# A change to a kernel

A Trainium2 kernel in raw Bass. Each change is traced through the code before it is run; then its result is given, and at the end why.

## The inputs

From the reference program:

~~~python
kernel_name = 'mk_seq_preln_d2_jaxref_r8_16e28b'
~~~

The reference program's inputs, by name, type and shape:

~~~text
L0_attn_x: float32 [32, 256, 128]
L0_attn_w_in: float32 [384, 128]
L0_attn_b_in: float32 [384]
L0_attn_w_out: float32 [128, 128]
L0_attn_b_out: float32 [128]
L0_ffn_W_base: float32 [128, 128]
L0_ffn_b_base: float32 [128]
L0_ffn_Wd1: float32 [8, 128, 32]
L0_ffn_bd1: float32 [8, 32]
L0_ffn_Wd2: float32 [8, 32, 128]
L0_ffn_bd2: float32 [8, 128]
L0_ffn_Wa_down: float32 [8, 128, 64]
L0_ffn_ba_down: float32 [8, 64]
L0_ffn_Wa_up: float32 [8, 64, 128]
L0_ffn_ba_up: float32 [8, 128]
L1_attn_W_attn: float32 [128, 384]
L1_attn_W_proj: float32 [128, 128]
L1_ffn_W_r: float32 [128, 128]
L1_ffn_W_k: float32 [128, 128]
L1_ffn_W_v: float32 [128, 128]
L1_ffn_mu_r: float32 [128]
L1_ffn_mu_k: float32 [128]
~~~

## The kernel

This version passes the check below. Parts that the changes do not touch are left out, as marked.

~~~python
import concourse.bass as bass
from concourse import mybir
from contextlib import ExitStack
F32, BF16, U32 = mybir.dt.float32, mybir.dt.bfloat16, mybir.dt.uint32
ALU, ACT, AX = mybir.AluOpType, mybir.ActivationFunctionType, mybir.AxisListType
NB, T, D = 32, 256, 128
P = 128
NT = T // P
H, HD = 16, 8
NPART = 3
KROWS = NPART * NPART * HD
MROWS = NPART
NBUF = 3
EPS = 1e-5
class Seq:
# ... lines 16 to 21 left out
    def times(self, n, more=0):
        value = self.const * n + more
        return value if self.turn is None else self.turn * (self.per_turn * n) + value
def live(b):
    return b.turn is not None or 0 <= b.const < NB
def begun(b):
    return b.turn is not None or b.const >= 0
def upto(b, per=1, more=None):
    if b.turn is None and b.const >= NB:
        b, more = Seq(NB - 1), None
    return b.times(per, per if more is None else more)
# ... lines 33 to 35 left out
def run_steps(eng, step, first, last, behind=2, ahead=3, nbuf=NBUF):
# ... lines 37 to 44 left out
def attention(nc, name, x_sb, x_loaded, w, causal):
# ... lines 46 to 51 left out
    for region in range(2):
        for ab in range(2):
            for kt in range(NT):
                if causal and kt == 1:
                    b_chunks.append((region, ab, kt, range(4), P))
                else:
                    b_chunks += [(region, ab, kt, range(2), 0), (region, ab, kt, range(2, 4), 0)]
                group_last.append(len(b_chunks) - 1)
# ... lines 60 to 65 stand in the diff
        a_slots[c * 3 // 4 if not causal else c * 5 // 6].append(c)
    pv_slots, pv_tail = [[] for _ in range(NBC)], []
# ... lines 68 to 73 stand in the diff
            return ctx.enter_context(nc.sbuf_tensor(f"{name}_{nm}", shape, dt))
        def sem(nm):
            return ctx.enter_context(nc.semaphore(f"{name}_{nm}"))
# ... lines 77 to 79 left out
        rstd = sb("rstd", [P, NBUF, NT])
        xn = sb("xn", [P, NBUF, NT, D])
        xnT = sb("xnT", [P, NBUF, T])
# ... lines 83 to 89 stand in the diff
        negmax = sb("negmax", [P, NBUF, NT, H])
        mresid = sb("mresid", [P, NT, H])
        mparts = sb("mparts", [P, NBUF, NT, NPART, H], BF16)
# ... lines 93 to 99 stand in the diff
        bank_a = [bank("a0"), bank("a1")]
        bank_b = [bank("b0"), bank("b1")]
        bank_o = [bank("o0"), bank("o1")]
        m0, m1 = bank("m0"), bank("m1")
        maxT_ps = m1[0:NPART * H, 0:T // 2].bitcast(BF16)
        stats_done, meanvar_done, vareps_done, rstd_done, xn_done = map(
            sem, ("stats_done", "meanvar_done", "vareps_done", "rstd_done", "xn_done"))
# ... lines 107 to 113 stand in the diff
        b_scored, exp_done, probs_ready = sem("b_scored"), sem("exp_done"), sem("probs_ready")
# ... lines 115 to 127 stand in the diff
        def _(sp):
            def step(s, r):
                b, n = s + 2, (r + 2) % NBUF
                if live(b):
                    sp.wait_ge(parts_ready, upto(b))
                    sp.sem_inc(apart, 1)
# ... lines 134 to 145 stand in the diff
                    sp.sem_inc(apart, 1)
                    dst = qstack[KROWS:KROWS + MROWS, n, :].rearrange("p (h t) -> p h t", h=H)
                    sp.dma_start(dst, maxT[:, n, :]).then_inc(maxrow_loaded, 16)
            sp.wait_ge(consts_set, 4)
            run_steps(sp, step, -2, NB - 2)
        @block.gpsimd
        def _(pool):
            nc.gpsimd.memset(kstack[64:P, :, :], 1.0).then_inc(consts_set, 1)
            pool.wait_ge(consts_set, 1)
# ... lines 155 to 161 stand in the diff
                pool.wait_ge(exp_done, upto(b, NBC, c + 1))
                pool.sem_inc(apart, 1)
                n = len(groups)
# ... lines 165 to 168 left out
            def split(s, r):
                b, n = s + 2, (r + 2) % NBUF
                if not live(b):
                    return
                if causal:
                    for i in range(2):
# ... lines 175 to 202 stand in the diff
                    pool.wait_ge(meanvar_done, upto(b, NT))
                    pool.sem_inc(apart, 1)
                    nc.gpsimd.tensor_scalar(vareps[:, n, :], meanvar[:, n, :, 1], EPS, None, ALU.add).then_inc(vareps_done, 1)
                    pool.wait_ge(vareps_done, b.times(1, 1))
                    pool.sem_inc(apart, 1)
                    nc.gpsimd.tensor_tensor(rstd[:, n, :], vareps[:, n, :], w["neghalf"][:, 0:NT], ALU.pow)\
                        .then_inc(rstd_done, 1)
            def split_max(s, r):
# ... lines 211 to 214 left out
                pool.sem_inc(apart, 1)
                m = [mparts[:, n, :, i, :] for i in range(NPART)]
                src = negmax[:, n, :, :]
                nc.gpsimd.tensor_copy(m[0], src).then_inc(msplit_step, 1)
                pool.wait_ge(msplit_step, b.times(3, 1))
                pool.sem_inc(apart, 1)
                nc.gpsimd.tensor_tensor(mresid[:, :, :], src, m[0], ALU.subtract).then_inc(msplit_step, 1)
                pool.wait_ge(msplit_step, b.times(3, 2))
                pool.sem_inc(apart, 1)
                nc.gpsimd.tensor_copy(m[1], mresid[:, :, :]).then_inc(msplit_step, 1)
                pool.wait_ge(msplit_step, b.times(3, 3))
                pool.sem_inc(apart, 1)
                nc.gpsimd.tensor_tensor(m[2], mresid[:, :, :], m[1], ALU.subtract).then_inc(mparts_ready, 1)
            def step(s, r):
                for c in range(NBC):
                    if causal and live(s):
# ... lines 231 to 238 stand in the diff
                        split_max(s, r)
            run_steps(pool, step, -3, NB)
        @block.scalar
        def _(act):
            def move_out(b, n, region):
                if live(b):
                    act.wait_ge(pv_done, upto(b, NG, (region + 1) * NG // 2))
                    nc.scalar.activation(outT[:, n, region * T:(region + 1) * T], bank_o[region][:, 0:T],
                                         ACT.Copy).then_inc(out_moved, 1)
            def step(s, r):
                move_out(s - 1, (r - 1) % NBUF, 1)
                b, n = s + 2, (r + 2) % NBUF
                if live(b):
                    act.wait_ge(xnT_in_m0, upto(b))
                    nc.scalar.activation(xnT[:, n, :], m0[:, 0:T], ACT.Copy).then_inc(xnT_ready, 1)
                for c in range(NBC):
                    if live(s):
# ... lines 256 to 258 left out
                        else:
                            if begun(s - 1):
# ... lines 261 to 263 left out
                    if c == 2 and live(b) and not causal:
                        act.wait_ge(q_in_m1, upto(b))
                        nc.scalar.activation(qk[:, n, 0, :], m1[:, 0:T], ACT.Identity, bias=w["bq_scaled"][:, :],
# ... lines 267 to 278 stand in the diff
                if live(b):
                    act.wait_ge(maxT_in_m1, upto(b))
                    nc.scalar.activation(maxT[:, n, :], maxT_ps, ACT.Copy).then_inc(maxT_ready, 1)
            run_steps(act, step, -2, NB)
        @block.vector
        def _(dve):
# ... lines 285 to 292 left out
            def spread(s, r):
                b, n = s + 3, r
                if live(b):
# ... lines 296 to 299 left out
                    dve.sem_inc(apart, 1)
                    for t in range(NT):
                        nc.vector.bn_aggr(meanvar[:, n, t, :], stats[:, n, t, :]).then_inc(meanvar_done, 1)
            def centre(s, r):
                b, n = s + 3, r
                if live(b):
# ... lines 306 to 308 left out
                    for t in range(NT):
                        nc.vector.tensor_scalar(xn[:, n, t, :], x_sb[:, bass.ds(b.times(T, t * P), P)],
                                                meanvar[:, n, t, 0:1], rstd[:, n, t:t + 1],
                                                ALU.subtract, ALU.mult).then_inc(xn_done, 1)
            def rope(s, r, i):
                b = s + 2
                if live(b) and causal:
                    dve.wait_ge((q_in_m1, k_in_m0)[i], upto(b))
                    if begun(b - 1):
                        dve.wait_ge(qk_ready, upto(b - 1, 2))
                    nc.vector.tensor_tensor(roped[:, i, :, :], (m1, m0)[i][:, :].rearrange("p (a t) -> p a t", a=2),
                                            w["rope"][:, i, :, :], ALU.mult).then_inc(qk_moved, 1)
            def value(s, r):
                b, n = s + 2, (r + 2) % NBUF
                if live(b) and not causal:
                    dve.wait_ge(v_in_psum, upto(b))
                    for t in range(NT):
                        dst = strided_pairs(vpad[:, n, t, :].rearrange("p (g u) -> p g u", u=64))
                        src = m0[:, t * P:(t + 1) * P].rearrange("p (g a d) -> p g a d", a=2, d=HD)
                        bias = w["bv"][:, :].rearrange("p (g a d) -> p g a d", a=2, d=HD)
                        nc.vector.tensor_tensor(dst, src, bias, ALU.add).then_inc(v_ready, 1)
            def invert(s, r):
# ... lines 331 to 337 stand in the diff
                    dve.wait_ge(y_in_psum, upto(b))
                    tile = x_sb[:, bass.ds(b.times(T), T)]
                    nc.vector.tensor_tensor(tile, m1[:, 0:T], tile, ALU.add).then_inc(x_updated, 1)
            def step(s, r):
                b, n = s + 1, (r + 1) % NBUF
                for c in range(NA):
                    if c == 3:
                        rope(s, r, 0)
                    if c == 4:
# ... lines 347 to 354 stand in the diff
                update(s, r)
                centre(s, r)
            dve.wait_ge(consts_set, 4)
# ... lines 358 to 361 left out
        def _(pe):
            def score_a(b, n, c):
                if not live(b):
                    return
                if c == 0:
                    pe.wait_ge(stacks_loaded, upto(b, 16 * NSTACK))
# ... lines 368 to 376 left out
                    nc.tensor.matmul(masked, w["ident_bf"][:, :], w["mask"][:, 0:len(heads), :],
                                     start=True, stop=False, skip_group_check=True)
                for i, h in enumerate(heads):
                    last = nc.tensor.matmul(
# ... lines 381 to 384 left out
                last.then_inc(a_scored, 1)
            def score_b(b, n, c):
# ... lines 387 to 390 left out
                region, ab, kt, groups, q0 = b_chunks[c]
# ... lines 392 to 397 left out
                for i, j in enumerate(groups):
                    h = region * 8 + j * 2 + ab
                    last = nc.tensor.matmul(
# ... lines 401 to 403 left out
                last.then_inc(b_scored, 1)
            def weigh(b, n, g):
# ... lines 406 to 409 left out
                region, ab, kt, groups, q0 = b_chunks[group_last[g]]
                if g % (NG // 2) == 0:
                    if begun(b - 1):
                        pe.wait_ge(out_moved, upto(b - 1, 2, region + 1))
                pe.wait_ge(probs_ready, upto(b, NBC, group_last[g] + 1))
                nq = T - q0
                for j in range(4):
                    h = region * 8 + j * 2 + ab
                    c = next(c for c in range(NBC) if b_chunks[c][:3] == (region, ab, kt) and j in b_chunks[c][3])
                    i = j - b_chunks[c][3][0]
                    last = nc.tensor.matmul(
                        bank_o[region][32 * j:32 * j + 32, q0:T],
# ... lines 422 to 424 left out
                last.then_inc(pv_done, 1)
            def transpose_x(s, r):
                b, n = s + 2, (r + 2) % NBUF
# ... lines 428 to 434 stand in the diff
                        last = nc.tensor.transpose(m0[:, t * P:(t + 1) * P], xn[:, n, t, :], w["ident"][:, :])
                    last.then_inc(xnT_in_m0, 1)
            def project_q(s, r):
                b, n = s + 2, (r + 2) % NBUF
                if live(b):
                    pe.wait_ge(xnT_ready, upto(b))
                    if begun(s - 2):
                        pe.wait_ge(x_updated, upto(s - 2))
                    if begun(s):
# ... lines 444 to 447 left out
            def project_k(s, r):
                b, n = s + 2, (r + 2) % NBUF
                if live(b) and causal:
                    nc.tensor.matmul(m0[:, 0:T], w["wk"][:, :], xnT[:, n, :], start=True, stop=True)
                    nc.tensor.matmul(m0[:, T:2 * T], w["wkrot"][:, :], xnT[:, n, :],
                                     start=True, stop=True).then_inc(k_in_m0, 1)
            def project_v(s, r):
                b, n = s + 2, (r + 2) % NBUF
                if live(b):
                    if causal:
                        pe.wait_ge(qk_moved, upto(b, 2))
                    for t in range(NT):
# ... lines 460 to 472 stand in the diff
                    pe.wait_ge(normed, upto(b))
                    pe.wait_ge(qk_moved if causal else qk_ready, upto(s + 2, 2))
                    for t in range(NT):
                        for region in range(2):
                            last = nc.tensor.matmul(
                                m1[:, t * P:(t + 1) * P],
                                outTn[:, n, region * T + t * P:region * T + (t + 1) * P],
                                w["wo"][:, region, :], start=(region == 0), stop=(region == 1))
                    last.then_inc(y_in_psum, 1)
            def transpose_max(s, r):
                b, n = s + 1, (r + 1) % NBUF
                if live(b):
                    if begun(s - 1):
                        pe.wait_ge(x_updated, upto(s - 1))
                    pe.wait_ge(qk_moved if causal else qk_ready, upto(s + 2, 2))
                    pe.wait_ge(mparts_ready, upto(b))
                    pe.sem_inc(apart, 1)
                    for t in range(NT):
                        last = nc.tensor.transpose(
                            maxT_ps[:, t * P:(t + 1) * P],
                            mparts[:, n, t, :, :].rearrange("p a h -> p (a h)"), w["ident_bf"][:, :])
                    last.then_inc(maxT_in_m1, 1)
            def step(s, r):
                for g in pv_tail:
                    weigh(s - 1, (r - 1) % NBUF, g)
                for c in range(NBC):
                    if c == 0:
                        transpose_x(s, r)
                    if c == 2:
                        project_q(s, r)
                    if c == 3:
# ... lines 504 to 512 stand in the diff
                    score_b(s, r, c)
                    for g in pv_slots[c]:
                        weigh(s, r, g)
                transpose_max(s, r)
            pe.wait_ge(consts_set, 4)
            run_steps(pe, step, -2, NB)
def expert_ffn(nc, x_sb, w, wa_down, ba_down, wa_up, ba_up):
# ... lines 520 to 524 left out
    with ctx:
        def sb(nm, shape, dt=F32):
            return ctx.enter_context(nc.sbuf_tensor(f"f0_{nm}", shape, dt))
        def sem(nm):
            return ctx.enter_context(nc.semaphore(f"f0_{nm}"))
# ... lines 530 to 550 left out
        stats_done, meanvar_done, vareps_done, rstd_done, xn_done = map(
            sem, ("stats_done", "meanvar_done", "vareps_done", "rstd_done", "xn_done"))
        xnT_in_psum, xnT_ready, h_in_psum, h_biased, h_ready = map(
            sem, ("xnT_in_psum", "xnT_ready", "h_in_psum", "h_biased", "h_ready"))
        moments_in_psum, moments_weighed, loss_in_psum, loss_moved, best_found, expert_known = map(
            sem, ("moments_in_psum", "moments_weighed", "loss_in_psum", "loss_moved", "best_found",
                  "expert_known"))
        down_in_psum, hid_ready, y_in_psum, x_updated, consts_set = map(
            sem, ("down_in_psum", "hid_ready", "y_in_psum", "x_updated", "consts_set"))
        adapter_loaded = [sem(f"adapter_loaded{n}") for n in range(NBF)]
        base_loaded, apart = sem("base_loaded"), sem("apart")
# ... lines 562 to 566 left out
        def _(sp):
            for n in range(NBF):
                sp.dma_start(wu_sel[R + 1:R + 2, n, :], w["b_base_dram"]).then_inc(base_loaded, 16)
            sp.wait_ge(base_loaded, 16 * NBF)
            def step(s, n):
                if not live(s):
                    return
                sp.wait_ge(expert_known, upto(s))
                sp.sem_inc(apart, 1)
                if begun(s - NBF):
                    sp.wait_ge(y_in_psum, upto(s - NBF))
                    sp.sem_inc(apart, 1)
                e = sp.value_load(best_at[0:1, n, 0:1], min_val=0, max_val=E - 1)
                sp.dma_start(wd_sel[:, n, :], wa_down[bass.ds(e * D, D), :]).then_inc(adapter_loaded[n], 16)
                sp.dma_start(bd_sel[:, n, :], ba_down[bass.ds(e * R, R), :]).then_inc(adapter_loaded[n], 16)
                sp.dma_start(wu_sel[0:R, n, :], wa_up[bass.ds(e * R, R), :]).then_inc(adapter_loaded[n], 16)
                sp.dma_start(wu_sel[R:R + 1, n, :], ba_up[bass.ds(e, 1), :]).then_inc(adapter_loaded[n], 16)
            steps(sp, step, 0, NB - 1)
        @block.gpsimd
        def _(pool):
            nc.gpsimd.memset(hx[:, :, :, OC:OC + 1], 1.0).then_inc(consts_set, 1)
            pool.wait_ge(consts_set, 1)
            nc.gpsimd.memset(hidT[R:R + 2, :, :], 1.0).then_inc(consts_set, 1)
            def step(s, n):
                b, n = s + 2, (n + 2) % NBF
                if live(b):
                    pool.wait_ge(meanvar_done, upto(b, NT))
                    pool.sem_inc(apart, 1)
# ... lines 595 to 597 left out
                    nc.gpsimd.tensor_tensor(rstd[:, n, :], vareps[:, n, :], w["neghalf"][:, 0:NT], ALU.pow)\
# ... lines 599 to 601 left out
        def _(act):
            def step(s, r):
# ... lines 604 to 614 left out
                if live(b):
# ... lines 616 to 618 left out
                    for t in range(NT):
                        ap = hx[:, n, t, 0:P]
                        dims = [list(x) for x in ap.ap]
                        dst = bass.AP(ap.tensor, ap.offset, [dims[0], [H1C, 2], dims[1]])
                        nc.scalar.activation(dst, hpre[:, n, t, :].rearrange("p (g h) -> p g h", g=2),
                                             ACT.Relu).then_inc(h_ready, 1)
            act.wait_ge(consts_set, NCONST)
            steps(act, step, -1, NB + 1)
        @block.vector
        def _(dve):
            def norm(s, r):
                b, n = s + 2, (r + 2) % NBF
                if live(b):
# ... lines 632 to 635 left out
                    dve.sem_inc(apart, 1)
                    for t in range(NT):
                        nc.vector.bn_aggr(meanvar[:, n, t, :], stats[:, n, t, :]).then_inc(meanvar_done, 1)
            def centre(s, r):
                b, n = s + 2, (r + 2) % NBF
                if live(b):
# ... lines 642 to 644 left out
                    for t in range(NT):
                        nc.vector.tensor_scalar(hx[:, n, t, XC:XC + D], x_sb[:, bass.ds(b.times(T, t * P), P)],
                                                meanvar[:, n, t, 0:1], rstd[:, n, t:t + 1],
                                                ALU.subtract, ALU.mult).then_inc(xn_done, 1)
# ... lines 649 to 681 left out
        def _(pe):
            def step(s, r):
                b, n = s + 1, (r + 1) % NBF
                if live(b):
# ... lines 686 to 688 left out
                    for t in range(NT):
                        last = nc.tensor.transpose(ps_x[:, t * P:(t + 1) * P], hx[:, n, t, XC:XC + D],
# ... lines 691 to 699 left out
                if live(s):
# ... lines 701 to 703 left out
                    for g in range(2):
                        for t in range(NT):
                            last = nc.tensor.matmul(
# ... lines 707 to 709 left out
                if live(s + 1):
                    pe.wait_ge(xnT_ready, upto(s + 1))
                    pe.wait_ge(h_biased, upto(s))
                    for t in range(NT):
                        last = nc.tensor.matmul(ps_h[:, t * 2 * P:(t + 1) * 2 * P],
# ... lines 715 to 717 left out
                if live(b):
# ... lines 719 to 721 left out
                    for t in range(NT):
                        nc.tensor.matmul(ps_y[:, t * P:(t + 1) * P], xnT[:, m, t * P:(t + 1) * P],
                                         w["w_base"][:, :], start=True, stop=False)
                        last = nc.tensor.matmul(ps_y[:, t * P:(t + 1) * P], hidT[:, m, t * P:(t + 1) * P],
# ... lines 726 to 736 left out
                    nc.tensor.matmul(ps_l[0:1, 0:E], w["ones"][0:1, 0:1], w["neg_bias_loss"][:, :],
                                     start=False, stop=True).then_inc(loss_in_psum, 1)
            pe.wait_ge(consts_set, NCONST)
            steps(pe, step, -1, NB + 1)
def channel_mix(nc, x_sb, w, out):
    ctx = ExitStack()
    with ctx:
        def sb(nm, shape, dt=F32):
            return ctx.enter_context(nc.sbuf_tensor(f"f1_{nm}", shape, dt))
        def sem(nm):
            return ctx.enter_context(nc.semaphore(f"f1_{nm}"))
# ... lines 748 to 768 left out
        v_in_psum, gated_ready, result_ready, stored, consts_set = map(
            sem, ("v_in_psum", "gated_ready", "result_ready", "stored", "consts_set"))
        apart = sem("apart")
# ... lines 772 to 776 left out
        def _(sp):
            def step(s, r):
                b = s - 1
                if live(b):
                    sp.wait_ge(result_ready, upto(b))
                    sp.sem_inc(apart, 1)
                    src = x_sb[:, bass.ds(b.times(T), T)].rearrange("p (t d) -> p t d", t=NT)
                    sp.dma_start(out_v[:, bass.ds(b.times(NT), NT), :], src).then_inc(stored, 16)
            steps(sp, step, 1, NB)
            sp.wait_ge(stored, 16 * NB)
        @block.gpsimd
        def _(pool):
            nc.gpsimd.memset(xnT[:, :, 0:1], 0.0).then_inc(consts_set, 1)
            def step(s, r):
# ... lines 791 to 796 left out
                if live(b):
                    pool.wait_ge(meanvar_done, upto(b, NT))
                    pool.sem_inc(apart, 1)
# ... lines 800 to 802 left out
                    nc.gpsimd.tensor_tensor(rstd[:, n, :], vareps[:, n, :], w["neghalf"][:, 0:NT], ALU.pow)\
# ... lines 804 to 806 left out
        def _(act):
            def step(s, r):
                b, n = s + 1, (r + 1) % NBUF
                if live(b):
                    act.wait_ge(xnT_in_psum, upto(b))
                    nc.scalar.activation(xnT[:, n, 1:1 + T], ps_x[:, 0:T], ACT.Copy).then_inc(xnT_ready, 1)
# ... lines 813 to 820 left out
            act.wait_ge(consts_set, 1)
            steps(act, step, -1, NB)
        @block.vector
        def _(dve):
            def step(s, r):
                b, n = s + 2, (r + 2) % NBUF
                if live(b):
# ... lines 828 to 831 left out
                    dve.sem_inc(apart, 1)
# ... lines 833 to 841 left out
                if live(b):
                    dve.wait_ge(delta_ready, upto(b))
                    for i, mu in enumerate(("mu_r", "mu_k")):
                        nc.vector.scalar_tensor_tensor(out=mixed[:, n, i, :], in0=delta[:, n, :],
                                                       scalar=w[mu][:, :], in1=xnT[:, n, 0:T],
                                                       op0=ALU.mult, op1=ALU.add).then_inc(mixed_ready, 1)
                b, n = s + 2, (r + 2) % NBUF
                if live(b):
                    dve.wait_ge(rstd_done, upto(b))
                    for t in range(NT):
                        nc.vector.tensor_scalar(xn[:, n, t, :], x_sb[:, bass.ds(b.times(T, t * P), P)],
                                                meanvar[:, n, t, 0:1], rstd[:, n, t:t + 1],
                                                ALU.subtract, ALU.mult).then_inc(xn_done, 1)
                b, n = s - 1, (r - 1) % NBUF
                if live(b):
                    dve.wait_ge(gated_ready, upto(b))
                    tile = x_sb[:, bass.ds(b.times(T), T)]
                    nc.vector.scalar_tensor_tensor(out=tile, in0=gated[:, n, :], scalar=0.5, in1=tile,
                                                   op0=ALU.mult, op1=ALU.add).then_inc(result_ready, 1)
            steps(dve, step, -2, NB)
        @block.tensor
        def _(pe):
            def step(s, r):
                b, n = s + 1, (r + 1) % NBUF
                if live(b):
# ... lines 867 to 869 left out
                    for t in range(NT):
                        last = nc.tensor.transpose(ps_x[:, t * P:(t + 1) * P], xn[:, n, t, :], w["ident"][:, :])
                    last.then_inc(xnT_in_psum, 1)
                if live(s):
# ... lines 874 to 880 left out
                    for t in range(NT):
                        last = nc.tensor.matmul(ps_r[:, t * P:(t + 1) * P], mixed[:, r, 0, t * P:(t + 1) * P],
                                                w["w_rT"][:, :], start=True, stop=True)
                    last.then_inc(r_in_psum, 1)
                b, n = s - 1, (r - 1) % NBUF
                if live(b):
# ... lines 887 to 889 left out
                    for t in range(NT):
                        last = nc.tensor.matmul(ps_v[:, t * P:(t + 1) * P], k_act[:, n, t * P:(t + 1) * P],
                                                w["w_vT"][:, :], start=True, stop=True)
                    last.then_inc(v_in_psum, 1)
            pe.wait_ge(consts_set, 1)
            steps(pe, step, -1, NB)
def transformer_kernel(nc, a, out):
    E, HE = 8, 32
    ctx = ExitStack()
    with ctx:
        def sb(nm, shape, dt=F32):
            return ctx.enter_context(nc.sbuf_tensor(nm, shape, dt))
        x_sb = sb("x_sb", [P, NB * NT * D])
        x_loaded = ctx.enter_context(nc.semaphore("x_loaded"))
        w = {nm: sb(nm, shape) for nm, shape in (
            ("l0_wq", [P, P]), ("l0_wk", [P, P]), ("l0_wv", [P, P]), ("l0_wo", [P, 2, P]),
# ... lines 906 to 912 stand in the diff
            ("w_rT", [P, P]), ("w_kT", [P, P]), ("w_vT", [P, P]), ("mu_r", [P, 1]), ("mu_k", [P, 1]))}
        w["ident_bf"] = sb("ident_bf", [P, P], BF16)
        w["mask"] = sb("mask", [P, 4, P], BF16)
# ... lines 916 to 920 left out
        with inner:
# ... lines 922 to 925 left out
            loaded, squared, products, tables = (inner.enter_context(nc.semaphore(nm)) for nm in
# ... lines 927 to 929 left out
            for nm in ("l0_bv", "bd1"):
                row = a[nm + "_row"]
                n = row.shape[1]
                dst = w[nm]
# ... lines 934 to 939 left out
            first = NBUF * NT
            @block.sync
            def _(sp):
                for dst, src in loads[0::2]:
                    sp.dma_start(dst, src).then_inc(loaded, 16)
                sp.dma_start(x_t[:, 0:first, :], x_v[:, 0:first, :]).then_inc(x_loaded, 16)
                sp.dma_start(x_t[:, first:, :], x_v[:, first:, :]).then_inc(x_loaded, 16)
            @block.scalar
            def _(act):
                for dst, src in loads[1::2]:
                    act.dma_start(dst, src).then_inc(loaded, 16)
            @block.vector
            def _(dve):
# ... lines 953 to 955 left out
                nc.vector.tensor_copy(w["ident_bf"][:, :], w["ident"][:, :])
                for i in range(4):
                    nc.vector.tensor_copy(w["mask"][:, i, :], w["mask_f"][:, :])
# ... lines 959 to 963 left out
                for g in range(2):
                    gram, cross, ones = ((0, P, 2 * P), (P + 1, 0, P))[g]
# ... lines 966 to 968 left out
                    nc.vector.tensor_tensor(w2b2[:, g, :], ps[2][:, g * E:(g + 1) * E], w["expert_of"][:, g, :],
                                            ALU.mult).then_inc(tables, 1)
# ... lines 971 to 974 left out
                    nc.vector.tensor_scalar(mw[:, g, ones:ones + 1], w2b2_sum[:, g:g + 1], 2.0, None, ALU.mult)
            @block.tensor
            def _(pe):
                pe.wait_ge(loaded, 16 * len(loads))
                for g in range(2):
                    w2T = w["wd2T"][:, g * P:(g + 1) * P]
                    nc.tensor.matmul(ps[g][:, 0:P], w2T, w2T, start=True, stop=True)
                    nc.tensor.matmul(ps[2][:, g * E:(g + 1) * E], w2T, w["bd2T"][:, :], start=True, stop=True)
# ... lines 983 to 989 stand in the diff
        expert_ffn(nc, x_sb, w, a["wa_down"], a["ba_down"], a["wa_up"], a["ba_up"])
        attention(nc, "a1", x_sb, None, shared | {nm[3:]: w[nm] for nm in w if nm.startswith("l1_")}, causal=True)
        channel_mix(nc, x_sb, w, out)
def kernel(**inputs):
    import numpy as np
    import concourse.bacc as _bacc
    from concourse.bass_utils import run_bass_kernel_spmd as _run
    i = {k: np.asarray(v) for k, v in inputs.items()}
    E, HE = 8, 32
# ... lines 999 to 1008 stand in the diff
        "l0_wq": w_in[0:P][dh].T, "l0_wk": w_in[P:2 * P][dh].T, "l0_wv": w_in[2 * P:].T,
        "l0_wo": padded_out(i["L0_attn_w_out"].T, i["L0_attn_b_out"]),
        "l0_bq": i["L0_attn_b_in"][0:P][dh][:, None], "l0_bk": i["L0_attn_b_in"][P:2 * P][dh][:, None],
# ... lines 1012 to 1015 left out
        "wd1": i["L0_ffn_Wd1"].transpose(1, 0, 2).reshape(D, E * HE),
        "wd2": i["L0_ffn_Wd2"].reshape(2, P, D).transpose(1, 0, 2),
        "wd2T": i["L0_ffn_Wd2"].reshape(E * HE, D).T, "bd2T": i["L0_ffn_bd2"].T,
# ... lines 1019 to 1021 left out
    inv = (1.0 / 10000.0 ** (np.arange(0, HD, 2, dtype=np.float32) / HD)).astype(np.float32)
    freqs = np.arange(T, dtype=np.float32)[:, None] * inv[None, :]
    emb = np.concatenate([freqs, freqs], axis=-1).T
    sign = np.where(np.arange(HD) < HD // 2, -1.0, 1.0)[:, None]
    table = np.stack([np.cos(emb), np.sin(emb) * sign], axis=1).astype(np.float32)
# ... lines 1027 to 1038 stand in the diff
    arr |= {k: v.astype(np.float32) for k, v in consts.items()}
    names = list(arr)
    arr |= {"x": i["L0_attn_x"].reshape(NB * T, D), "l0_bv_row": i["L0_attn_b_in"][None, 2 * P:],
            "bd1_row": i["L0_ffn_bd1"].reshape(1, E * HE), "b_base": i["L0_ffn_b_base"][None, :],
            "wa_down": i["L0_ffn_Wa_down"].reshape(E * D, 64), "ba_down": i["L0_ffn_ba_down"].reshape(E * 64, 1),
            "wa_up": i["L0_ffn_Wa_up"].reshape(E * 64, D), "ba_up": i["L0_ffn_ba_up"]}
    nc = _bacc.Bacc("TRN2", target_bir_lowering=False, num_devices=1)
    arrays, aps = {}, {"_names": names}
    for name, v in arr.items():
        v = np.ascontiguousarray(v)
# ... lines 1049 to 1054 left out
~~~

## The check

Each version is built for the chip and then run in the instruction-level simulator with its race detector on. The run must end, and the outputs must be finite and agree with the reference within bounds. A version can fail by a data race, a semaphore race, a deadlock, NaN or inf, wrong values, a read of memory that it has not written, or a refusal by the build. The simulator fills memory that was never written with NaN and refuses most reads of bytes that still belong to an earlier tile.

## Change 1, to the kernel above

~~~diff
--- before.py
+++ after.py
@@ -60,6 +60,7 @@
     NA, NBC, NG = len(a_chunks), len(b_chunks), len(group_last)
     NP = 6 if causal else 8
     assert NBC % NP == 0 and NA % 2 == 0 and NBC % 2 == 0
+    ROUND_SLOT = 4 if causal else 3
     group_of = [next(g for g in range(NG) if group_last[g] >= c) for c in range(NBC)]
     a_slots = [[] for _ in range(NBC)]
     for c in range(NA):
@@ -68,6 +69,7 @@
     for g in range(NG):
         at = group_last[g] + 3
         (pv_slots[at] if at < NBC else pv_tail).append(g)
+    scratch = nc.dram_tensor(f"{name}_scratch", (NBUF, 3 * NPART - 1, P, T), BF16).ap()
     ctx = ExitStack()
     with ctx:
         def sb(nm, shape, dt=F32):
@@ -83,7 +85,7 @@
         qk = sb("qk", [P, NBUF, 2, T])
         roped = sb("roped", [P, 2, 2, T]) if causal else None
         resid = sb("resid", [P, 2, T])
-        parts = sb("parts", [P, NBUF, NPART, 2, T], BF16)
+        parts = sb("parts", [P, NBUF, 2 * NPART, T], BF16)
         qstack = sb("qstack", [P, NBUF, H * T], BF16)
         kstack = sb("kstack", [P, NBUF, H * T], BF16)
         vpad = sb("vpad", [P, NBUF, NT, H * 32])
@@ -93,7 +95,8 @@
         maxT = sb("maxT", [NPART * H, NBUF, T], BF16)
         probs = sb("probs", [P, NP, 2 * T])
         outT = sb("outT", [P, NBUF, 2 * T])
-        recip = sb("recip", [P, NBUF, 2 * T])
+        recip = sb("recip", [P, NBUF, NT * H])
+        recip16 = sb("recip16", [P, 2 * NT, P])
         outTn = sb("outTn", [P, NBUF, 2 * T])
         def bank(nm):
             return ctx.enter_context(nc.psum_tensor(f"{name}_{nm}", [P, 512], F32))
@@ -107,7 +110,8 @@
         xnT_in_m0, xnT_ready = sem("xnT_in_m0"), sem("xnT_ready")
         q_in_m1, k_in_m0, qk_moved, qk_ready = sem("q_in_m1"), sem("k_in_m0"), sem("qk_moved"), sem("qk_ready")
         v_in_psum, v_ready = sem("v_in_psum"), sem("v_ready")
-        split_step, parts_ready, stacks_loaded = sem("split_step"), sem("parts_ready"), sem("stacks_loaded")
+        part_rounded, part_taken, parts_ready, stacks_loaded = map(
+            sem, ("part_rounded", "part_taken", "parts_ready", "stacks_loaded"))
         a_scored, a_maxed = sem("a_scored"), sem("a_maxed")
         msplit_step, mparts_ready, maxT_in_m1, maxT_ready, maxrow_loaded = map(
             sem, ("msplit_step", "mparts_ready", "maxT_in_m1", "maxT_ready", "maxrow_loaded"))
@@ -115,13 +119,19 @@
         if not causal:
             probs_ready = exp_done
         pv_done, out_moved = sem("pv_done"), sem("out_moved")
-        den_in_m0, recip_done, normed = sem("den_in_m0"), sem("recip_done"), sem("normed")
+        recip_spread = sem("recip_spread")
+        den_in_m0, recip_done, recip_in_m0, normed = map(sem, ("den_in_m0", "recip_done", "recip_in_m0", "normed"))
         y_in_psum, x_updated, consts_set = sem("y_in_psum"), sem("x_updated"), sem("consts_set")
+        def stack_rows(n, which):
+            ap = scratch[n, which * NPART, :, :]
+            return bass.AP(ap.tensor, ap.offset,
+                           [[which * P * T, NPART], [H * T, NPART * HD], [1, H * T]])
         def strided_pairs(pairs):
             ap = pairs[:, :, 0:HD]
             dims = [list(x) for x in ap.ap]
-            return bass.AP(ap.tensor, ap.offset, [dims[0], dims[1], [40, 2], dims[2]])
-        NSTACK = 2 * NPART * NPART
+            return bass.AP(ap.tensor, ap.offset, [dims[0], dims[1], [48, 2], dims[2]])
+        parts_stored = sem("parts_stored")
+        NSTACK = 2
         apart = sem("apart")
         block = ctx.enter_context(nc.Block())
         @block.sync
@@ -134,12 +144,12 @@
                     if begun(b - NBUF):
                         sp.wait_ge(b_scored, upto(b - NBUF, NBC))
                         sp.sem_inc(apart, 1)
-                    for i in range(NPART):
-                        for j in range(NPART):
-                            rows = slice((NPART * i + j) * HD, (NPART * i + j + 1) * HD)
-                            for stack, which, part in ((qstack, 0, i), (kstack, 1, j)):
-                                dst = stack[rows, n, :].rearrange("d (h t) -> d h t", h=H)
-                                sp.dma_start(dst, parts[:, n, part, which, :]).then_inc(stacks_loaded, 16)
+                    for slot, first, count in ((0, 0, 2 * NPART), (2 * NPART, NPART, NPART - 1)):
+                        sp.dma_start(scratch[n, slot:slot + count, :, :].rearrange("a p t -> p a t"),
+                                     parts[:, n, first:first + count, :]).then_inc(parts_stored, 16)
+                    sp.wait_ge(parts_stored, b.times(32, 32))
+                    sp.dma_start(qstack[0:KROWS, n, :], stack_rows(n, 0)).then_inc(stacks_loaded, 16)
+                    sp.dma_start(kstack[0:KROWS, n, :], stack_rows(n, 1)).then_inc(stacks_loaded, 16)
                 b, n = s + 1, (r + 1) % NBUF
                 if live(b):
                     sp.wait_ge(maxT_ready, upto(b))
@@ -155,7 +165,7 @@
             nc.gpsimd.memset(vpad[:, :, :, :], 0.0).then_inc(consts_set, 1)
             pool.wait_ge(consts_set, 2)
             pairs = vpad[:, :, :, :].rearrange("p n t (g u) -> p (n t) g u", u=64)
-            nc.gpsimd.memset(pairs[:, :, :, 16:24], 1.0).then_inc(consts_set, 1)
+            nc.gpsimd.memset(pairs[:, :, :, 8:16], 1.0).then_inc(consts_set, 1)
             nc.gpsimd.memset(pairs[:, :, :, 56:64], 1.0).then_inc(consts_set, 1)
             def mask(b, c):
                 region, ab, kt, groups, q0 = b_chunks[c]
@@ -175,28 +185,11 @@
                         pool.wait_ge(qk_moved, upto(b, 2, i + 1))
                         nc.gpsimd.tensor_tensor(qk[:, n, i, :], roped[:, i, 0, :], roped[:, i, 1, :], ALU.add)\
                             .then_inc(qk_ready, 1)
-                pool.wait_ge(qk_ready, upto(b, 2))
-                pool.sem_inc(apart, 1)
-                if begun(b - NBUF):
-                    pool.wait_ge(stacks_loaded, upto(b - NBUF, 16 * NSTACK))
-                    pool.sem_inc(apart, 1)
-                src, p = qk[:, n, :, :], [parts[:, n, i, :, :] for i in range(NPART)]
-                nc.gpsimd.tensor_copy(p[0], src).then_inc(split_step, 1)
-                pool.wait_ge(split_step, b.times(3, 1))
-                pool.sem_inc(apart, 1)
-                nc.gpsimd.tensor_tensor(resid[:, :, :], src, p[0], ALU.subtract).then_inc(split_step, 1)
-                pool.wait_ge(split_step, b.times(3, 2))
-                pool.sem_inc(apart, 1)
-                nc.gpsimd.tensor_copy(p[1], resid[:, :, :]).then_inc(split_step, 1)
-                pool.wait_ge(split_step, b.times(3, 3))
-                pool.sem_inc(apart, 1)
+                src, p = qk[:, n, :, :], [parts[:, n, i::NPART, :] for i in range(NPART)]
+                pool.wait_ge(part_rounded, upto(b, 2, 1))
+                nc.gpsimd.tensor_tensor(resid[:, :, :], src, p[0], ALU.subtract).then_inc(part_taken, 1)
+                pool.wait_ge(part_rounded, upto(b, 2))
                 nc.gpsimd.tensor_tensor(p[2], resid[:, :, :], p[1], ALU.subtract).then_inc(parts_ready, 1)
-            def normalise(s, r):
-                b, n = s - 1, (r - 1) % NBUF
-                if live(b):
-                    pool.wait_ge(recip_done, upto(b))
-                    nc.gpsimd.tensor_tensor(outTn[:, n, :], outT[:, n, :], recip[:, n, :], ALU.mult)\
-                        .then_inc(normed, 1)
             def inverse_spread(s, r):
                 b, n = s + 3, r
                 if live(b):
@@ -231,8 +224,6 @@
                         mask(s, c)
                     if c == 4:
                         split(s, r)
-                    if c == 7:
-                        normalise(s, r)
                     if c == NBC - 4:
                         inverse_spread(s, r)
                     if c == NBC - 1:
@@ -267,12 +258,30 @@
                                              scale=float(HD) ** -0.5).then_inc(qk_ready, 1)
                         nc.scalar.activation(qk[:, n, 1, :], m1[:, T:2 * T], ACT.Identity, bias=w["bk"][:, :])\
                             .then_inc(qk_ready, 1)
-                    if c == 5 and live(b) and causal:
+                    if c == 4 and live(b) and causal:
                         act.wait_ge(v_in_psum, upto(b))
                         for t in range(NT):
                             dst = strided_pairs(vpad[:, n, t, :].rearrange("p (g u) -> p g u", u=64))
                             src = m0[:, t * P:(t + 1) * P].rearrange("p (g a d) -> p g a d", a=2, d=HD)
                             nc.scalar.activation(dst, src, ACT.Copy).then_inc(v_ready, 1)
+                    if c == ROUND_SLOT and live(b):
+                        act.wait_ge(qk_ready, upto(b, 2))
+                        if begun(b - NBUF):
+                            act.wait_ge(parts_stored, upto(b - NBUF, 32))
+                        nc.scalar.activation(parts[:, n, 0::NPART, :], qk[:, n, :, :], ACT.Copy)\
+                            .then_inc(part_rounded, 1)
+                    if c == 7 and live(s - 1):
+                        act.wait_ge(recip_done, upto(s - 1))
+                        if begun(s - 2):
+                            act.wait_ge(recip_in_m0, upto(s - 2))
+                        ap = recip[:, (r - 1) % NBUF, :]
+                        each16 = bass.AP(ap.tensor, ap.offset, [*[list(x) for x in ap.ap], [0, 16]])
+                        nc.scalar.activation(recip16[:, :, :].rearrange("p a (h c) -> p (a h) c", c=16), each16,
+                                             ACT.Copy).then_inc(recip_spread, 1)
+                    if c == ROUND_SLOT + 2 and live(b):
+                        act.wait_ge(part_taken, upto(b))
+                        nc.scalar.activation(parts[:, n, 1::NPART, :], resid[:, :, :], ACT.Copy)\
+                            .then_inc(part_rounded, 1)
                     if c == group_last[NG // 2 - 1] + 4:
                         move_out(s, r, 0)
                 b, n = s + 1, (r + 1) % NBUF
@@ -331,7 +340,12 @@
                 b, n = s - 1, (r - 1) % NBUF
                 if live(b):
                     dve.wait_ge(den_in_m0, upto(b))
-                    nc.vector.reciprocal(recip[:, n, :], m0[:, :]).then_inc(recip_done, 1)
+                    nc.vector.reciprocal(recip[:, n, :], m0[:, 0:NT * H]).then_inc(recip_done, 1)
+            def normalise(s, r):
+                b, n = s - 1, (r - 1) % NBUF
+                if live(b):
+                    dve.wait_ge(recip_in_m0, upto(b))
+                    nc.vector.tensor_tensor(outTn[:, n, :], m0[:, :], outT[:, n, :], ALU.mult).then_inc(normed, 1)
             def update(s, r):
                 b = s - 1
                 if live(b):
@@ -347,8 +361,10 @@
                         rope(s, r, 1)
                     if c == 6:
                         value(s, r)
+                    if c == 7:
+                        invert(s, r)
                     if c == 9:
-                        invert(s, r)
+                        normalise(s, r)
                     if c == NA - 1:
                         spread(s, r)
                     maxima(b, n, c)
@@ -428,7 +444,7 @@
                 if live(b):
                     pe.wait_ge(xn_done, upto(b, NT))
                     if begun(s - 2):
-                        pe.wait_ge(recip_done, upto(s - 2))
+                        pe.wait_ge(normed, upto(s - 2))
                     if begun(b - 1):
                         pe.wait_ge(v_ready, upto(b - 1, NT))
                     for t in range(NT):
@@ -460,13 +476,27 @@
                         last = nc.tensor.matmul(m0[:, t * P:(t + 1) * P], xnT[:, n, t * P:(t + 1) * P],
                                                 w["wv"][:, :], start=True, stop=True)
                     last.then_inc(v_in_psum, 1)
-            def spread_den(s, r):
+            def pick_den(s, r):
                 b, n = s - 1, (r - 1) % NBUF
                 if live(b):
                     pe.wait_ge(out_moved, upto(b, 2))
                     pe.wait_ge(v_ready, upto(s + 2, NT))
-                    nc.tensor.matmul(m0[:, :], w["den_sel"][:, :], outT[:, n, :], start=True, stop=True)\
-                        .then_inc(den_in_m0, 1)
+                    for t in range(NT):
+                        for region in range(2):
+                            at = (t * 2 + region) * H // 2
+                            last = nc.tensor.matmul(m0[:, at:at + H // 2],
+                                                    outT[:, n, region * T + t * P:region * T + (t + 1) * P],
+                                                    w["den_pick"][:, :], start=True, stop=True)
+                    last.then_inc(den_in_m0, 1)
+            def spread_recip(s, r):
+                b, n = s - 1, (r - 1) % NBUF
+                if live(b):
+                    pe.wait_ge(recip_spread, upto(b))
+                    for t in range(NT):
+                        for region in range(2):
+                            last = nc.tensor.transpose(m0[:, region * T + t * P:region * T + (t + 1) * P],
+                                                       recip16[:, t * 2 + region, :], w["ident"][:, :])
+                    last.then_inc(recip_in_m0, 1)
             def project_out(s, r):
                 b, n = s - 1, (r - 1) % NBUF
                 if live(b):
@@ -504,9 +534,11 @@
                         project_k(s, r)
                     if c == 4:
                         project_v(s, r)
-                    if c == 6:
-                        spread_den(s, r)
-                    if c == 9:
+                    if c == 5:
+                        pick_den(s, r)
+                    if c == 8:
+                        spread_recip(s, r)
+                    if c == 10:
                         project_out(s, r)
                     for a in a_slots[c]:
                         score_a(s + 1, (r + 1) % NBUF, a)
@@ -906,7 +938,7 @@
             ("l0_bq", [P, 1]), ("l0_bk", [P, 1]), ("l0_bv", [P, P]), ("l0_bq_scaled", [P, 1]),
             ("l1_wq", [P, P]), ("l1_wqrot", [P, P]), ("l1_wk", [P, P]), ("l1_wkrot", [P, P]),
             ("l1_wv", [P, P]), ("l1_wo", [P, 2, P]), ("rope", [P, 2, 2, T]),
-            ("ident", [P, P]), ("mask_f", [P, P]), ("den_sel", [P, P]), ("neghalf", [P, NT]), ("ones", [P, 1]),
+            ("ident", [P, P]), ("mask_f", [P, P]), ("den_pick", [P, H // 2]), ("neghalf", [P, NT]), ("ones", [P, 1]),
             ("w_base", [P, D]), ("wd1", [P, E * HE]), ("bd1", [P, NT, E * HE]),
             ("wd2", [P, 2, D]), ("wd2T", [P, E * HE]), ("bd2T", [P, E]), ("block_mask", [P, P]),
             ("expert_of", [P, 2, E]),
@@ -983,7 +1015,7 @@
                 pe.wait_ge(squared, 1)
                 nc.tensor.matmul(ps[3][0:1, 0:E], w["ones"][:, :], bd2T_sq[:, :], start=True, stop=True)\
                     .then_inc(products, 1)
-        shared = {nm: w[nm] for nm in ("ident", "ident_bf", "mask", "den_sel", "neghalf", "rope")}
+        shared = {nm: w[nm] for nm in ("ident", "ident_bf", "mask", "den_pick", "neghalf", "rope")}
         w["b_base_dram"] = a["b_base"]
         attention(nc, "a0", x_sb, x_loaded,
                   shared | {nm[3:]: w[nm] for nm in w if nm.startswith("l0_")}, causal=False)
@@ -999,10 +1031,10 @@
     dh = np.arange(P).reshape(H, HD).T.reshape(-1)
     rot = np.arange(P).reshape(H, 2, HD // 2)[:, ::-1].reshape(-1)
     def padded_out(wT, bias=None):
-        z = np.zeros((2, 4, 32, P), wT.dtype)
-        z[:, :, 0:16] = wT.reshape(2, 4, 16, P)
+        z = np.zeros((2, 4, 2, 16, P), wT.dtype)
+        z[:, :, :, 0:HD] = wT.reshape(2, 4, 2, HD, P)
         if bias is not None:
-            z[0, 0, 16] = bias
+            z[0, 0, 0, HD] = bias
         return z.reshape(2, P, P).transpose(1, 0, 2)
     w_in, wa = i["L0_attn_w_in"], i["L1_attn_W_attn"]
     arr = {
@@ -1027,12 +1059,11 @@
     scale = np.float32(HD ** -0.5)
     rope = np.stack([table * scale, table], axis=1)
     own = np.arange(P)
-    den = own - own % 32 + np.where(own % 32 < 16, own % 32 + 16, own % 32)
     row = np.arange(P)[:, None]
     consts = {
         "rope": np.repeat(rope, H, axis=0),
         "ident": np.eye(P), "mask_f": np.where(own[None, :] > own[:, None], -2.0 ** 126, 0.0),
-        "den_sel": (row == den[None, :]) * 1.0, "neghalf": np.full((P, NT), -0.5), "ones": np.ones((P, 1)),
+        "den_pick": (row == 16 * np.arange(H // 2)[None, :] + HD) * 1.0, "neghalf": np.full((P, NT), -0.5), "ones": np.ones((P, 1)),
         "block_mask": (row // HE == own[None, :] // HE) * 1.0,
         "expert_of": np.stack([(g * 4 + row // HE == np.arange(E)[None, :]) * 1.0 for g in range(2)], axis=1),
     }
~~~

### Trace

1. Hunks in order.
   - `ROUND_SLOT` is 4 (causal) or 3, and a DRAM `scratch` of (3, 8, 128, 256) BF16 is added.
   - `parts` becomes [P, NBUF, 6, T], `recip` [P, NBUF, 32], and `recip16` [P, 4, 128] is new.
   - `split_step` goes. `part_rounded`, `part_taken`, `recip_spread`, `recip_in_m0` and `parts_stored` arrive, and `NSTACK` is 2.
   - The pair step goes 40 to 48 and the ones columns 16:24 to 8:16.
   - SP bounces parts through `scratch`. Pool keeps only the subtractions and loses `normalise`. ACT rounds parts and builds `recip16`; its V copy moves from c 5 to c 4.
   - DVE inverts at c 7 and normalises at c 9. PE runs `pick_den` at 5, `spread_recip` at 8, `project_out` at 10; `transpose_x` waits on `normed`.
   - `den_pick` replaces `den_sel`, and `padded_out` changes.

2. V layout. A 64-column pair holds the even head at 0:8 with ones at 8:16, and the odd head at 48:56 with ones at 56:64. Modulo 32 the output rows are V 0-7, den 8-15, V 16-23, den 24-31. `z[:, :, :, 0:HD]` over (2,4,2,16,P) puts weights on V rows and zero elsewhere. The bias at `z[0,0,0,8]` sits on a den row, which becomes den × 1/den = 1. This agrees.

3. Denominators. `den_pick` column k selects row 16k+8, head k = 2j+ab of a region. Each matmul gives [128 queries, 8] at `at` = 0, 8, 16, 24 for (t,region) = (0,0),(0,1),(1,0),(1,1), filling `m0[:, 0:32]`. Later `start=True` calls clear bits over the bank but, as the Trainium skill's PSUM page states, not data, and nothing accumulates here. `each16` repeats every value 16 times, so `recip16[:, t*2+region, 16h+c]` holds head h. Its transpose puts row 16h+c at columns `region*T+t*P`, matching `outT`. The DVE multiply then has one PSUM input and one SBUF input, both 512 wide, which is legal.

4. Does the scratch give all nine part products? Parts 0-2 are q and 3-5 are k, since `i::NPART` picks i and i+3. Slots 0-5 copy them, and slots 6,7 copy k0,k1. A slot is 32768 elements, or 8 rows of H*T = 4096, and partition d*16+h lands at d*4096+h*256. With `which` = 0 the outer step is 0: rows are q0,q1,q2 three times. With `which` = 1 group g starts at slot 3+g: k0k1k2, k1k2k0, k2k0k1. Every (q,k) pair occurs once. Group 2 ends at slot 7, the last one. The destination is [72, 4096] against a [3,24,4096] source; the removed code likewise paired [8,16,256] with [128,256], so the shapes need not match in this builder.

5. Scratch and stack ordering. The stores give 32 increments per batch, and SP waits `b.times(32, 32)`: 32, 64, ..., 1024. The next stores come only after that wait, so no partial counts mix. Scratch slot n is rewritten for batch 3 after `b_scored` of batch 0, which follows PE's wait on `stacks_loaded`, so those loads have finished reading.

6. Could batch b+1's stack increments meet the wait 32(b+1)? PE takes that wait in `score_a(b)` at c 0 of step b-1. `project_q` for b+1 is at c 2 of that step, and `qk_ready`, the parts and SP's loads for b+1 follow from it. So b+1's loads cannot be issued before the wait is met.

7. Parts and `resid`. ACT waits `qk_ready` and `parts_stored` of b-3, then writes part 0; Pool waits the first rounding, writes `resid`, and raises `part_taken`. ACT reads `resid`, writes part 1; Pool waits the second and writes part 2. Can Pool overwrite `resid` for b+1 while its own read for b runs? `parts_ready(b)` leads through SP, the stack loads, `score_a(b)`, `project_q(b+1)`, `qk_ready(b+1)` and ACT back to Pool, so it is ordered. The removed Pool wait on `qk_ready` is inherited through ACT.

8. Bank `m0` in a middle step s. `pick_den` waits `v_ready(s+2)`. The reciprocal follows `den_in_m0`; ACT follows `recip_done`; the transposes follow `recip_spread`, hence the read of columns 0:32. Normalise follows `recip_in_m0`. The next step's `transpose_x` waits `normed` of that batch. Everything on this bank is chained. `recip16` has one slot, guarded by `recip_in_m0` of s-2. `recip` slot reuse is covered since `den_in_m0(b)` comes after PE's wait for `recip_spread(b-1)`.

9. `outT` and `outTn`. ACT rewrites `outT` slot n after `pv_done(b)`, and PE issued those matmuls after waiting `normed(b-3)`. DVE rewrites `outTn` after its own earlier `y_in_psum` wait in `update`. Both are closed.

10. Deadlock, causal, NBC = 12, group ends 1,2,4,5,7,8,10,11. At c 4 ACT waits for Pool's two adds; Pool's mask 4 needs the fifth exp. Its deciding ACT lines are left out, but exp stands ahead of the V and rounding blocks in the loop body. DVE's rope at c 4 needs `project_k` at PE slot 3. Pool then blocks in `split` until ACT c 6. Does PE need a mask meanwhile? Slots 4, 5 and 7 weigh groups needing 2, 3 and 5 masks, and five are done. Slot 8 needs six, but ACT reaches c 6 without it: chunk 6 reuses a probs buffer freed at slot 4. ACT c 7 needs DVE's reciprocal, fed by slot 5; slot 8 needs ACT c 7; DVE c 9 needs slot 8. The A-score assignment lets DVE get that far: a chunk 8 goes in slot 6 both ways. No cycle.

11. Non-causal: DVE's value add at c 6 feeds `pick_den` in slot 5, using `v_in_psum` from slot 4 and maxima whose chunks 0-5 go in slots 0-3. Rounding at c 3 and 5 follows ACT's own q/k writes at c 2. In the ending steps `upto` clamps to batch 31, and the `live` guards agree on producers and consumers.

12. Operands. ACT reads fp32 SBUF and writes BF16 `parts` and fp32 `recip16` to SBUF; Pool touches no PSUM; SBUF shrinks, as `recip` falls from 6144 to 384 bytes and `recip16` adds 2048. The [0,16] read repeats a source only. ACT's V copy at c 4 still waits `v_in_psum`, issued after the tail weighing of b-3, so `vpad` is free.

13. Forecast: no fault was found. The riskiest new access is the stack load out of `scratch`, closed by `sp.wait_ge(parts_stored, b.times(32, 32))`. What remains is the builder's acceptance of the hand-built patterns and the unseen exp lines. A pass is expected.

Verdict before the run: it passes the check (chance of passing: 84 in 100).

### Result

The version passed the check.

## Why change 1 passed

A near version was refused by the build:

~~~text
AssertionError: matmul: the stationary operand (lhsT) lowers to [[96, 128], [1, 8], [0, 16]], which must be a [K, M] pattern with exactly one free dimension (got 3 dims including the partition dim); slice or rearrange lhsT so its free dims merge (the compiler back end: "RHS AP can only have one free dimension")
  line 544, in _: run_steps(pe, step, -2, NB)
  line 39, in run_steps: step(Seq(s), s % nbuf)
  line 534, in step: spread_recip(s, r)
  line 491, in spread_recip: last = nc.tensor.transpose(m0[:, region * T + t * P:region * T + (t + 1) * P],
~~~

From that version to this one (the hunks that bear on the fault; 2 others are left out):

~~~diff
--- before.py
+++ after.py
@@ -97,4 +97,5 @@
         outT = sb("outT", [P, NBUF, 2 * T])
         recip = sb("recip", [P, NBUF, NT * H])
+        recip16 = sb("recip16", [P, 2 * NT, P])
         outTn = sb("outTn", [P, NBUF, 2 * T])
         def bank(nm):
@@ -119,4 +120,5 @@
             probs_ready = exp_done
         pv_done, out_moved = sem("pv_done"), sem("out_moved")
+        recip_spread = sem("recip_spread")
         den_in_m0, recip_done, recip_in_m0, normed = map(sem, ("den_in_m0", "recip_done", "recip_in_m0", "normed"))
         y_in_psum, x_updated, consts_set = sem("y_in_psum"), sem("x_updated"), sem("consts_set")
@@ -269,4 +271,12 @@
                         nc.scalar.activation(parts[:, n, 0::NPART, :], qk[:, n, :, :], ACT.Copy)\
                             .then_inc(part_rounded, 1)
+                    if c == 7 and live(s - 1):
+                        act.wait_ge(recip_done, upto(s - 1))
+                        if begun(s - 2):
+                            act.wait_ge(recip_in_m0, upto(s - 2))
+                        ap = recip[:, (r - 1) % NBUF, :]
+                        each16 = bass.AP(ap.tensor, ap.offset, [*[list(x) for x in ap.ap], [0, 16]])
+                        nc.scalar.activation(recip16[:, :, :].rearrange("p a (h c) -> p (a h) c", c=16), each16,
+                                             ACT.Copy).then_inc(recip_spread, 1)
                     if c == ROUND_SLOT + 2 and live(b):
                         act.wait_ge(part_taken, upto(b))
@@ -482,13 +492,9 @@
                 b, n = s - 1, (r - 1) % NBUF
                 if live(b):
-                    pe.wait_ge(recip_done, upto(b))
+                    pe.wait_ge(recip_spread, upto(b))
                     for t in range(NT):
                         for region in range(2):
-                            at = (t * 2 + region) * H // 2
-                            ap = recip[:, n, at:at + H // 2]
-                            dims = [list(x) for x in ap.ap]
-                            each16 = bass.AP(ap.tensor, ap.offset, [*dims, [0, 16]])
                             last = nc.tensor.transpose(m0[:, region * T + t * P:region * T + (t + 1) * P],
-                                                       each16, w["ident"][:, :])
+                                                       recip16[:, t * 2 + region, :], w["ident"][:, :])
                     last.then_inc(recip_in_m0, 1)
             def project_out(s, r):
~~~

The easiest place to break was turning one reciprocal per query and head into 16 rows per head on PE. `recip` holds 8 values per (t, region), and the transpose into `m0` needs 128 columns.

The near version gave PE a view of `recip` with `[0, 16]` appended. The build refused it: as stationary operand (lhsT) it lowers to `[[96, 128], [1, 8], [0, 16]]`, two free dims that cannot merge, where "exactly one free dimension" is required. The rule comes from the message. The row step 96 is `NBUF` × `NT * H` = 3 × 32, which identifies `recip`.

In this version ACT makes the repeat real. `nc.scalar.activation(recip16[:, :, :].rearrange("p a (h c) -> p (a h) c", c=16), each16,` reads the repeated view, and PE takes `recip16[:, t * 2 + region, :]`, 128 contiguous elements in one free dim.

The extra copy needs its own order, and has it: ACT waits `recip_done` before reading `recip`, PE waits `recip_spread` before transposing, and ACT waits `recip_in_m0` of `s - 2` before overwriting the single `recip16`. The build accepted the operand and the simulator run passed; a run on a chip: not run.

The trace in hindsight. The forecast was right. Step 3 came nearest to the deciding place: it traced `recip16` through `each16` and the transpose, with the right columns, but never tested the stationary operand's free dims. Step 12 checked the `[0,16]` view only as a repeated source, and step 13 named the `scratch` load as riskiest, so the real build rule was left unexamined. Step 8 did close the ordering of the added copy.

Step 10 rested on left-out exp lines and an unseen `NA`; step 4 on the builder's pairing of unequal DMA shapes. The pass settles both for the build and the simulator.

To carry over. When a change feeds a matmul or transpose a hand-built repeating view, write out the stationary operand's pattern and count the free dims left once those that can merge have merged: without `perf_mode=DoubleRow` the build demands exactly one, so a step-0 repeat that leaves a second free dim cannot be passed as it is; copying it into a contiguous buffer first, as here, needs waits for both its read and its reuse.
